# Selective state-space scan layer with block-quantized gated feed-forward and two normalizations

A Trainium2 kernel in raw Bass, and a series of changes to it. Each change is traced through the code, then its result is given.

The kernel splits the 4 x 1024 tokens into 8 units of 512 and pipelines them in `run`: in one step unit `a` is loaded and prepared, unit `s` is scanned, and unit `f` goes through residual, normalization and feed-forward. SP issues most loads, the copies from `parts` into `stack`, and the stores; PE transposes, replicates channels and sums states; ScalarE evacuates PSUM and evaluates functions; GpSimd multiplies the states by `c_rep`; VectorE runs the convolution, the scans, the block quantization and the normalization. Buffers such as `x_tok`, `x_feat`, `stack`, `b_rep`, `c_rep` and `y_out` exist twice, by unit parity. All ordering between engines comes from explicit semaphores that only count upward, with per-unit thresholds that `Unit.at` and `Unit.nth` compute from the unit number. A loop of 3 passes covers two steps per pass, with plain integers before and after it and values snapped from the loop register inside it.

## The inputs

The reference program's inputs, by name, type and shape:

~~~text
L0_attn_x: float32 [4, 1024, 128]
L0_attn_conv_w: float32 [3, 128]
L0_attn_W_bc: float32 [128, 32]
L0_attn_b_bc: float32 [32]
L0_attn_W_dt: float32 [128, 8]
L0_attn_b_dt: float32 [8]
L0_attn_W_dtp: float32 [8, 128]
L0_attn_b_dtp: float32 [128]
L0_attn_A_log: float32 [128, 16]
L0_attn_Dcoeff: float32 [128]
L0_ffn_w_gate: float32 [352, 128]
L0_ffn_w_up: float32 [352, 128]
L0_ffn_w_down: float32 [128, 352]
~~~

## The kernel

This version passes the check below.

~~~python
import concourse.bass as bass
from concourse import mybir
from contextlib import ExitStack
fp32 = mybir.dt.float32
bf16 = mybir.dt.bfloat16
u16 = mybir.dt.uint16
ALU = mybir.AluOpType
ACT = mybir.ActivationFunctionType
AX = mybir.AxisListType
BATCH, LENGTH, D = 4, 1024, 128
N = 16
RANK = 8
INNER = 352
UNIT = 512
UNITS = BATCH * LENGTH // UNIT
TILES = UNIT // 128
E = 128 // N
GROUPS = D // E
QUAD = 32
QUADS = D // QUAD
PARTS = 3
STACK = PARTS * QUAD
BLOCK = 16
CHUNKS = [(0, 128), (128, 128), (256, 96)]
EPS = 1e-5
GROUP_OF = [(k % QUADS) * (GROUPS // QUADS) + k // QUADS for k in range(GROUPS)]
PRODUCTS = 8
ODD_STATES = 4
EXPONENT, MAGIC = 0x7F80, 1.5 * 2.0 ** 22
TIE_DOWN = 1.0 - 2.0 ** -23
DVE_PREP, DVE_FFN, ACT_PREP = 3, 22, 2
class Unit:
    def __init__(self, first, pair=None, multiples=None):
        self.first, self.pair, self.multiples = first, pair, multiples
    def at(self, each, more=0):
        if self.pair is None:
            return self.first * each + more
        return self.multiples[2 * each] + (self.first * each + more)
    def nth(self, each, more=0):
        if self.pair is None:
            return self.first // 2 * each + more
        return self.multiples[each] + (self.first // 2 * each + more)
    def beyond(self, n):
        return self.first >= n
def run(engine, step, multiples):
    step(None, None, Unit(0), 1)
    step(Unit(0), None, Unit(1), 0)
    with engine.Fori(0, UNITS // 2 - 1) as pair:
        of_pair = {m: engine.snap(pair * m) for m in multiples}
        units = [Unit(n, pair, of_pair) for n in range(4)]
        step(units[1], units[0], units[2], 1)
        step(units[2], units[1], units[3], 0)
    step(Unit(UNITS - 1), Unit(UNITS - 2), None, 1)
    step(None, Unit(UNITS - 1), None, 0)
class Order:
    def __init__(self, engine, semaphore, per_unit):
        self.engine, self.semaphore, self.per_unit = engine, semaphore, per_unit
    def unit(self, u):
        self.u, self.n = u, 0
    def link(self, instruction, met=None):
        self.n += 1
        instruction.then_inc(self.semaphore, 1)
        value = self.u.at(self.per_unit, self.n)
        if met is not None:
            if self.u.pair is not None:
                self.engine.reg_mov(self.counted, value)
                value = self.engine.snap(self.counted)
            self.engine.wait_ge(met, 1)
        self.engine.wait_ge(self.semaphore, value)
def build(nc, x, conv_w, w_bc, b_bc, w_dt, b_dt, w_dtp, b_dtp, a_log, dcoeff, w_gate, w_up, w_down, out):
    x_tiles = x.rearrange("b (h q p) d -> (b h) p q d", p=128, q=TILES)
    out_tiles = out.rearrange("b (h q p) d -> (b h) p q d", p=128, q=TILES)
    x_rows = x.rearrange("b l d -> d (b l)")
    ctx = ExitStack()
    with ctx:
        ctx.enter_context(nc.allow_non_contiguous_dma(reason="small weights by column; one row of x per unit"))
        def sb(name, shape, dt=fp32):
            return ctx.enter_context(nc.sbuf_tensor(name, shape, dt))
        def pb(name, shape):
            return ctx.enter_context(nc.psum_tensor(name, shape, fp32))
        def sem(name):
            return ctx.enter_context(nc.semaphore(name))
        ident = sb("ident", [128, 128])
        spread = sb("spread", [STACK, GROUPS // QUADS, N, E], bf16)
        member = sb("member", [128, N, E])
        member_e = sb("member_e", [128, E])
        gather = sb("gather", [128, GROUPS // QUADS, QUAD])
        wbc = sb("wbc", [128, 2 * N])
        wbc_rep = sb("wbc_rep", [128, 2, N, E])
        bbc_rep = sb("bbc_rep", [128, 2])
        wdt = sb("wdt", [128, RANK])
        bdt = sb("bdt", [RANK, 1])
        wdtp = sb("wdtp", [RANK, 128])
        bdtp = sb("bdtp", [128, 1])
        alog = sb("alog", [128, GROUPS])
        aexp = sb("aexp", [128, GROUPS])
        aneg = sb("aneg", [128, GROUPS])
        taps = sb("taps", [128, 3])
        taps_half = sb("taps_half", [128, 3])
        dskip = sb("dskip", [128, 1])
        dskip1 = sb("dskip1", [128, 1])
        half = sb("half", [128, TILES])
        WCOLS = 2 * 3 * D + INNER
        wraw = sb("wraw", [128, WCOLS])
        wquant = sb("wquant", [128, WCOLS])
        gate_t = sb("gate_t", [128, INNER])
        up_t = sb("up_t", [128, INNER])
        down_t = sb("down_t", [128, 3, D])
        x_tok = [sb(f"x_tok{h}", [128, TILES, D]) for h in range(2)]
        x_feat = [sb(f"x_feat{h}", [128, UNIT + 2]) for h in range(2)]
        conv = [sb(f"conv{j}", [128, UNIT]) for j in range(3)]
        tanh_c = sb("tanh_c", [128, UNIT])
        u_feat = sb("u_feat", [128, UNIT])
        low = sb("low", [RANK, UNIT])
        z_abs = sb("z_abs", [128, UNIT])
        z_exp = sb("z_exp", [128, UNIT])
        z_log = sb("z_log", [128, UNIT])
        z_relu = sb("z_relu", [128, UNIT])
        dtx = sb("dtx", [128, 2, UNIT])
        rest = sb("rest", [128, 2, UNIT])
        parts = sb("parts", [128, PARTS, 2, UNIT], bf16)
        stack = [sb(f"stack{h}", [STACK, QUADS, 2, UNIT], bf16) for h in range(2)]
        b_rep = [sb(f"b_rep{h}", [128, UNIT]) for h in range(2)]
        c_rep = [sb(f"c_rep{h}", [128, UNIT]) for h in range(2)]
        db = [sb(f"db{j}", [128, UNIT]) for j in range(2)]
        states = [sb("states0", [128, GROUPS, UNIT]), sb("states1", [128, ODD_STATES, UNIT])]
        product = sb("product", [128, PRODUCTS, UNIT])
        r_feat = sb("r_feat", [128, UNIT])
        stats = sb("stats", [128, TILES, 6])
        moments = sb("moments", [128, TILES, 2])
        var_eps = sb("var_eps", [128, TILES])
        rstd = sb("rstd", [128, TILES])
        x1 = sb("x1", [128, TILES, D])
        xq = sb("xq", [128, TILES, D])
        xq_t = sb("xq_t", [128, UNIT])
        gate = sb("gate", [128, TILES, INNER])
        up = sb("up", [128, TILES, INNER])
        hidden = sb("hidden", [128, TILES, INNER])
        hq = sb("hq", [128, TILES, INNER])
        hq_t = sb("hq_t", [128, 3, UNIT])
        res2 = sb("res2", [128, TILES, D])
        y_out = [sb(f"y_out{h}", [128, TILES, D]) for h in range(2)]
        QMAX = TILES * INNER
        q_amax = sb("q_amax", [128, QMAX // BLOCK])
        q_scale = sb("q_scale", [128, QMAX // BLOCK])
        q_recip = sb("q_recip", [128, QMAX // BLOCK])
        q_inv = sb("q_inv", [128, QMAX // BLOCK])
        q_norm = sb("q_norm", [128, QMAX])
        q_power = sb("q_power", [128, QMAX], bf16)
        q_magic = sb("q_magic", [128, QMAX], bf16)
        q_sum = sb("q_sum", [128, QMAX])
        ps_decay = [pb(f"ps_decay{j}", [128, UNIT]) for j in range(2)]
        ps_dtx = [pb(f"ps_dtx{j}", [128, UNIT]) for j in range(2)]
        ps_y = pb("ps_y", [128, UNIT])
        ps_prep = pb("ps_prep", [128, UNIT])
        ps_f1 = pb("ps_f1", [128, 512])
        ps_f2 = pb("ps_f2", [128, 512])
        w_in = sem("w_in")
        masks = sem("masks")
        small = sem("small")
        decay_in = sem("decay_in")
        selectors = sem("selectors")
        setup_order = sem("setup_order")
        wq_ready = sem("wq_ready")
        wt_ready = sem("wt_ready")
        wt_taken = sem("wt_taken")
        edges = sem("edges")
        x_in = [sem(f"x_in{h}") for h in range(2)]
        halo_in = [sem(f"halo_in{h}") for h in range(2)]
        prep_mm = sem("prep_mm")
        prep_evac = sem("prep_evac")
        conv_done = sem("conv_done")
        tanh_done = sem("tanh_done")
        u_done = sem("u_done")
        abs_done = sem("abs_done")
        relu_done = sem("relu_done")
        log_done = sem("log_done")
        dtx_done = sem("dtx_done")
        part_done = sem("part_done")
        rest_done = sem("rest_done")
        parts_done = sem("parts_done")
        stacked = sem("stacked")
        prep_order = sem("prep_order")
        act_order = sem("act_order")
        dt_rep = sem("dt_rep")
        dtx_rep = sem("dtx_rep")
        decay_done = sem("decay_done")
        db_done = sem("db_done")
        scan_done = sem("scan_done")
        product_done = sem("product_done")
        sum_done = sem("sum_done")
        res_done = sem("res_done")
        ffn_mm = sem("ffn_mm")
        ffn_evac = sem("ffn_evac")
        gate_evac = sem("gate_evac")
        up_evac = sem("up_evac")
        var_done = sem("var_done")
        rstd_done = sem("rstd_done")
        x1_done = sem("x1_done")
        xq_done = sem("xq_done")
        silu_done = sem("silu_done")
        hidden_done = sem("hidden_done")
        hq_done = sem("hq_done")
        res2_done = sem("res2_done")
        y_done = sem("y_done")
        stored = [sem(f"stored{h}") for h in range(2)]
        ffn_order = sem("ffn_order")
        block = ctx.enter_context(nc.Block())
        @block.sync
        def _(sp):
            for dst, src in (
                (wbc[:], w_bc), (wdt[:], w_dt), (wdtp[:], w_dtp),
                (bdt[:], b_dt.rearrange("(p a) -> p a", a=1)),
                (bdtp[:], b_dtp.rearrange("(p a) -> p a", a=1)),
                (dskip[:], dcoeff.rearrange("(p a) -> p a", a=1)),
                (taps[:], conv_w.rearrange("k d -> d k")),
            ):
                sp.dma_start(dst, src).then_inc(w_in, 16)
            for j in range(3):
                rows = CHUNKS[j][1]
                for i, w in enumerate((w_gate, w_up)):
                    sp.dma_start(wraw[0:rows, (i * 3 + j) * D:(i * 3 + j + 1) * D],
                                 w[CHUNKS[j][0]:CHUNKS[j][0] + rows, :]).then_inc(w_in, 16)
            sp.dma_start(wraw[:, 6 * D:6 * D + INNER], w_down).then_inc(w_in, 16)
            def load(a, o):
                unit = sp.snap(a.at(1))
                row = sp.snap(a.at(UNIT, -1 if o else UNIT))
                res_before = sp.snap(a.at(1, -1))
                if a.beyond(2):
                    sp.wait_ge(prep_mm, a.at(5, -2 * 5 + 1))
                sp.dma_start(x_tok[o][:], x_tiles[bass.ds(unit, 1)].rearrange("a p q d -> (a p) q d")).then_inc(x_in[o], 16)
                if a.beyond(2):
                    sp.wait_ge(res_done, res_before)
                halo = x_feat[1][:, 0:1] if o else x_feat[0][:, UNIT + 1:UNIT + 2]
                sp.dma_start(halo, x_rows[:, bass.ds(row, 1)]).then_inc(halo_in[o], 16)
            def restack(a, o):
                sp.wait_ge(parts_done, a.at(1, 1))
                for c in range(PARTS):
                    for q in range(QUADS):
                        sp.dma_start(stack[o][c * QUAD:(c + 1) * QUAD, q, :, :],
                                     parts[q * QUAD:(q + 1) * QUAD, c, :, :]).then_inc(stacked, 16)
            def step(s, f, a, p):
                if a is not None:
                    load(a, 1 - p)
                    restack(a, 1 - p)
                if f is not None:
                    unit = sp.snap(f.at(1))
                    sp.wait_ge(y_done, f.at(1, 1))
                    sp.dma_start(out_tiles[bass.ds(unit, 1)].rearrange("a p q d -> (a p) q d"), y_out[1 - p][:]).then_inc(stored[1 - p], 16)
            run(sp, step, (2, 10, 2 * GROUPS, 2 * UNIT))
            for h in range(2):
                sp.wait_ge(stored[h], 16 * (UNITS // 2))
        @block.scalar
        def _(act):
            a_view = a_log.rearrange("(g e) n -> e n g", e=E)
            b_view = b_bc.rearrange("(k n) -> n k", k=2)
            for e in range(E):
                act.dma_start(alog[e:128:E, :], a_view[e]).then_inc(decay_in, 16)
                act.dma_start(bbc_rep[e:128:E, :], b_view).then_inc(decay_in, 16)
            act.wait_ge(decay_in, 16 * 2 * E)
            nc.scalar.activation(aexp[:], alog[:], ACT.Exp).then_inc(small, 1)
            act.wait_ge(small, 1)
            nc.scalar.activation(aneg[:], aexp[:], ACT.Copy, scale=-1.0).then_inc(small, 1)
            act.wait_ge(wt_ready, 1)
            nc.scalar.activation(gate_t[:], ps_f1[:, 0:INNER], ACT.Copy).then_inc(wt_taken, 1)
            act.wait_ge(wt_ready, 2)
            nc.scalar.activation(up_t[:], ps_f2[:, 0:INNER], ACT.Copy).then_inc(wt_taken, 1)
            act.wait_ge(wt_ready, 3)
            for j, (_, rows) in enumerate(CHUNKS):
                nc.scalar.activation(down_t[0:rows, j, :], ps_prep[0:rows, j * D:(j + 1) * D],
                                     ACT.Copy).then_inc(wt_taken, 1)
            order = Order(act, act_order, ACT_PREP)
            def decay(s, k):
                act.wait_ge(dt_rep, s.at(GROUPS, k + 1))
                g = GROUP_OF[k]
                nc.scalar.activation(ps_decay[k % 2][:], ps_decay[k % 2][:], ACT.Exp,
                                     scale=aneg[:, g:g + 1]).then_inc(decay_done, 1)
            def prep(a, o, slot):
                if slot == 1:
                    act.wait_ge(prep_mm, a.at(5, 1))
                    if a.beyond(2):
                        act.wait_ge(res_done, a.at(1, -1))
                    nc.scalar.activation(x_feat[o][:, 1:UNIT + 1], ps_prep[:], ACT.Copy).then_inc(prep_evac, 1)
                if slot == 4:
                    act.wait_ge(conv_done, a.at(1, 1))
                    nc.scalar.activation(tanh_c[:], conv[2][:], ACT.Tanh).then_inc(tanh_done, 1)
                if slot == 6:
                    act.wait_ge(prep_mm, a.at(5, 2))
                    nc.scalar.activation(low[:], ps_prep[0:RANK, :], ACT.Identity,
                                         bias=bdt[:]).then_inc(prep_evac, 1)
                if slot == 8:
                    act.wait_ge(prep_mm, a.at(5, 3))
                    nc.scalar.activation(z_abs[:], ps_prep[:], ACT.Abs, bias=bdtp[:]).then_inc(abs_done, 1)
                    act.wait_ge(abs_done, a.at(1, 1))
                    order.unit(a)
                    order.link(nc.scalar.activation(z_exp[:], z_abs[:], ACT.Exp, scale=-1.0))
                    if a.beyond(1):
                        act.wait_ge(dtx_done, a.at(1))
                    order.link(nc.scalar.activation(z_log[:], z_exp[:], ACT.Ln, bias=1.0))
                    assert order.n == ACT_PREP
                if slot == 9:
                    act.wait_ge(prep_mm, a.at(5, 4))
                    if a.beyond(2):
                        act.wait_ge(db_done, a.at(GROUPS, -GROUPS))
                    nc.scalar.activation(b_rep[o][:], ps_prep[:], ACT.Identity,
                                         bias=bbc_rep[:, 0:1]).then_inc(prep_evac, 1)
                if slot == 10:
                    act.wait_ge(prep_mm, a.at(5, 5))
                    if a.beyond(2):
                        act.wait_ge(product_done, a.at(GROUPS, -GROUPS))
                    nc.scalar.activation(c_rep[o][:], ps_prep[:], ACT.Identity,
                                         bias=bbc_rep[:, 1:2]).then_inc(prep_evac, 1)
                if slot == 11:
                    act.wait_ge(dtx_done, a.at(1, 1))
                    if a.beyond(1):
                        act.wait_ge(stacked, a.at(16 * PARTS * QUADS))
                    nc.scalar.activation(parts[:, 0], dtx[:], ACT.Copy).then_inc(part_done, 1)
                if slot == 13:
                    act.wait_ge(rest_done, a.at(1, 1))
                    nc.scalar.activation(parts[:, 1], rest[:], ACT.Copy).then_inc(part_done, 1)
            def ffn(f, slot):
                if slot == 6:
                    act.wait_ge(ffn_mm, f.at(10, 2))
                    nc.scalar.activation(xq_t[:], ps_f1[:], ACT.Copy).then_inc(ffn_evac, 1)
                if slot == 7:
                    if f.beyond(1):
                        act.wait_ge(hidden_done, f.at(1))
                    for i in range(TILES):
                        act.wait_ge(ffn_mm, f.at(10, 3 + i))
                        nc.scalar.activation(gate[:, i, :], ps_f1[:, 0:INNER], ACT.Copy).then_inc(gate_evac, 1)
                        nc.scalar.activation(up[:, i, :], ps_f2[:, 0:INNER], ACT.Copy).then_inc(up_evac, 1)
                if slot == 8:
                    act.wait_ge(gate_evac, f.at(TILES, TILES))
                    nc.scalar.activation(gate[:], gate[:], ACT.Silu).then_inc(silu_done, 1)
                if slot == 13:
                    for j, (_, rows) in enumerate(CHUNKS):
                        act.wait_ge(ffn_mm, f.at(10, 7 + j))
                        nc.scalar.activation(hq_t[0:rows, j, :], (ps_f2 if j == 1 else ps_f1)[0:rows, :],
                                             ACT.Copy).then_inc(ffn_evac, 1)
            def step(s, f, a, p):
                for k in range(GROUPS):
                    if s is not None:
                        decay(s, k)
                    if a is not None:
                        prep(a, 1 - p, k)
                    if f is not None:
                        ffn(f, k)
            run(act, step, (2, 2 * ACT_PREP, 2 * TILES, 10, 20, 2 * GROUPS, 32 * PARTS * QUADS))
        @block.gpsimd
        def _(pool):
            nc.gpsimd.memset(ident[:], 0.0).then_inc(masks, 1)
            nc.gpsimd.memset(spread[:], 0.0).then_inc(masks, 1)
            nc.gpsimd.memset(member[:], 0.0).then_inc(masks, 1)
            nc.gpsimd.memset(half[:], -0.5).then_inc(masks, 1)
            pool.wait_ge(masks, 4)
            nc.gpsimd.affine_select(out=ident[:], in_=ident[:], compare_op=ALU.not_equal, fill=1.0, base=0,
                                    pattern=[[-1, 128]], channel_multiplier=1).then_inc(masks, 1)
            nc.gpsimd.affine_select(out=member[:], in_=member[:], compare_op=ALU.not_equal, fill=1.0, base=0,
                                    pattern=[[-E, N], [-1, E]], channel_multiplier=1).then_inc(masks, 1)
            for c in range(PARTS):
                pool.wait_ge(masks, 6 + c)
                nc.gpsimd.affine_select(out=spread[:], in_=spread[:], compare_op=ALU.not_equal, fill=1.0,
                                        base=-QUAD * c, pattern=[[-E, GROUPS // QUADS], [0, N], [-1, E]],
                                        channel_multiplier=1).then_inc(masks, 1)
            def times_c(s, k, p):
                pool.wait_ge(scan_done, s.at(GROUPS, k + 1))
                if k == 0:
                    pool.wait_ge(prep_evac, s.at(4, 4))
                if k % QUADS == 0 and (s.beyond(1) or k >= PRODUCTS):
                    pool.wait_ge(sum_done, s.at(GROUPS // QUADS, (k - PRODUCTS) // QUADS + 1))
                state = states[p][:, k % states[p].shape[1], :]
                nc.gpsimd.tensor_tensor(product[:, k % PRODUCTS, :], state, c_rep[p][:],
                                        ALU.mult).then_inc(product_done, 1)
            def power(f, n):
                pool.wait_ge(var_done, f.at(2, n + 1))
                nc.gpsimd.tensor_tensor(rstd[:], var_eps[:], half[:], ALU.pow).then_inc(rstd_done, 1)
            def ffn(f, slot):
                if slot == 3:
                    power(f, 0)
                if slot == 9:
                    pool.wait_ge(up_evac, f.at(TILES, TILES))
                    pool.wait_ge(silu_done, f.at(1, 1))
                    if f.beyond(1):
                        pool.wait_ge(hq_done, f.at(1))
                    nc.gpsimd.tensor_tensor(hidden[:], gate[:], up[:], ALU.mult).then_inc(hidden_done, 1)
                if slot == 14:
                    power(f, 1)
            def step(s, f, a, p):
                for k in range(GROUPS):
                    if s is not None:
                        times_c(s, k, p)
                    if f is not None:
                        ffn(f, k)
            run(pool, step, (2, 4, 8, 2 * GROUPS))
        @block.vector
        def _(dve):
            def quantize(src, dst, width, link):
                blocks = width // BLOCK
                def blocked(t):
                    return t.rearrange("p (b k) -> p b k", k=BLOCK)
                def spread_out(t):
                    return t.rearrange("p (b a) -> p b a", a=1).broadcast_to([128, blocks, BLOCK])
                link(nc.vector.tensor_reduce(out=q_amax[:, 0:blocks], in_=blocked(src), axis=AX.X, op=ALU.max,
                                             apply_absolute_value=True))
                link(nc.vector.tensor_scalar(q_scale[:, 0:blocks], q_amax[:, 0:blocks], 1.0 / 6.0, 1e-12,
                                             ALU.mult, ALU.max))
                link(nc.vector.reciprocal(q_recip[:, 0:blocks], q_scale[:, 0:blocks]))
                link(nc.vector.tensor_scalar(q_inv[:, 0:blocks], q_recip[:, 0:blocks], TIE_DOWN, None, ALU.mult))
                link(nc.vector.tensor_tensor(blocked(q_norm[:, 0:width]), blocked(src),
                                             spread_out(q_inv[:, 0:blocks]), ALU.mult))
                high = q_norm[:, 0:width].bitcast(u16).rearrange("p (w two) -> p w two", two=2)[:, :, 1]
                link(nc.vector.tensor_scalar(q_power[:, 0:width].bitcast(u16), high, EXPONENT, None,
                                             ALU.bitwise_and))
                link(nc.vector.tensor_scalar(q_magic[:, 0:width], q_power[:, 0:width], 1.0, MAGIC,
                                             ALU.max, ALU.mult))
                link(nc.vector.tensor_tensor(q_sum[:, 0:width], q_norm[:, 0:width], q_magic[:, 0:width], ALU.add))
                link(nc.vector.tensor_tensor(q_norm[:, 0:width], q_sum[:, 0:width], q_magic[:, 0:width],
                                             ALU.subtract))
                return nc.vector.tensor_tensor(blocked(dst), blocked(q_norm[:, 0:width]),
                                               spread_out(q_scale[:, 0:blocks]), ALU.mult)
            setup = Order(dve, setup_order, 0)
            setup.unit(Unit(0))
            nc.vector.memset(wraw[96:128, 2 * D:3 * D], 0.0)
            nc.vector.memset(wraw[96:128, 5 * D:6 * D], 0.0)
            nc.vector.memset(x_feat[0][:, 0:1], 0.0)
            setup.link(nc.vector.memset(x_feat[1][:, UNIT + 1:UNIT + 2], 0.0))
            dve.wait_ge(w_in, 16 * 14)
            for i in range(2):
                nc.vector.tensor_copy(
                    wbc_rep[:, i], wbc[:, i * N:(i + 1) * N].rearrange("p (n a) -> p n a", a=1)
                    .broadcast_to([128, N, E]))
            nc.vector.tensor_scalar(dskip1[:], dskip[:], 1.0, None, ALU.add)
            nc.vector.tensor_scalar(taps_half[:], taps[:], 0.5, None, ALU.mult)
            dve.wait_ge(masks, 9)
            setup.link(nc.vector.tensor_reduce(out=member_e[:], in_=member[:].rearrange("p n e -> p e n"),
                                               axis=AX.X, op=ALU.add))
            setup.link(nc.vector.memset(gather[:], 0.0))
            for j in range(GROUPS // QUADS):
                last = nc.vector.tensor_copy(gather[:, j, j * E:(j + 1) * E], member_e[:])
            last.then_inc(selectors, 1)
            quantize(wraw[:], wquant[:], WCOLS, setup.link).then_inc(wq_ready, 1)
            dve.wait_ge(wq_ready, 1)
            order_p = Order(dve, prep_order, DVE_PREP)
            order_f = Order(dve, ffn_order, DVE_FFN)
            order_f.counted = dve.alloc_register("counted")
            def scan(s, k, p):
                j = k % 2
                if k == 0:
                    dve.wait_ge(prep_evac, s.at(4, 3))
                dve.wait_ge(dtx_rep, s.at(GROUPS, k + 1))
                nc.vector.tensor_tensor(db[j][:], ps_dtx[j][:], b_rep[p][:], ALU.mult).then_inc(db_done, 1)
                if p == 1 and k >= ODD_STATES:
                    dve.wait_ge(product_done, s.at(GROUPS, k - ODD_STATES + 1))
                elif s.beyond(2):
                    dve.wait_ge(product_done, s.at(GROUPS, k - 2 * GROUPS + (GROUPS if p else 0) + 1))
                dve.wait_ge(decay_done, s.at(GROUPS, k + 1))
                dve.wait_ge(db_done, s.at(GROUPS, k + 1))
                nc.vector.tensor_tensor_scan(
                    out=states[p][:, k % states[p].shape[1], :], data0=ps_decay[j][:], data1=db[j][:],
                    initial=states[0][:, k, UNIT - 1:UNIT] if p else 0.0,
                    op0=ALU.mult, op1=ALU.add).then_inc(scan_done, 1)
            def prep(a, o, slot):
                link = order_p.link
                xf = x_feat[o]
                if slot == 2:
                    order_p.unit(a)
                    dve.wait_ge(prep_evac, a.at(4, 1))
                    dve.wait_ge(halo_in[o], a.nth(16, 16))
                    link(nc.vector.tensor_scalar(conv[0][:], xf[:, 0:UNIT], taps_half[:, 0:1], None, ALU.mult))
                    link(nc.vector.scalar_tensor_tensor(
                        out=conv[1][:], in0=xf[:, 1:UNIT + 1], scalar=taps_half[:, 1:2],
                        in1=conv[0][:], op0=ALU.mult, op1=ALU.add))
                    nc.vector.scalar_tensor_tensor(
                        out=conv[2][:], in0=xf[:, 2:UNIT + 2], scalar=taps_half[:, 2:3],
                        in1=conv[1][:], op0=ALU.mult, op1=ALU.add).then_inc(conv_done, 1)
                if slot == 5:
                    dve.wait_ge(tanh_done, a.at(1, 1))
                    if a.beyond(1):
                        dve.wait_ge(prep_mm, a.at(5))
                    nc.vector.scalar_tensor_tensor(
                        out=u_feat[:], in0=tanh_c[:], scalar=1.0, in1=conv[2][:],
                        op0=ALU.add, op1=ALU.mult).then_inc(u_done, 1)
                if slot == 8:
                    dve.wait_ge(abs_done, a.at(1, 1))
                    nc.vector.tensor_scalar(z_relu[:], ps_prep[:], bdtp[:], 0.0,
                                            ALU.add, ALU.max).then_inc(relu_done, 1)
                if slot == 10:
                    dve.wait_ge(relu_done, a.at(1, 1))
                    dve.wait_ge(act_order, a.at(ACT_PREP, 2))
                    if a.beyond(1):
                        dve.wait_ge(parts_done, a.at(1))
                    link(nc.vector.tensor_tensor(dtx[:, 0, :], z_relu[:], z_log[:], ALU.add))
                    assert order_p.n == DVE_PREP
                    nc.vector.tensor_tensor(dtx[:, 1, :], dtx[:, 0, :], xf[:, 1:UNIT + 1],
                                            ALU.mult).then_inc(dtx_done, 1)
                if slot == 12:
                    dve.wait_ge(part_done, a.at(2, 1))
                    nc.vector.tensor_tensor(rest[:], dtx[:], parts[:, 0], ALU.subtract).then_inc(rest_done, 1)
                if slot == 14:
                    dve.wait_ge(part_done, a.at(2, 2))
                    nc.vector.tensor_tensor(parts[:, 2], rest[:], parts[:, 1], ALU.subtract).then_inc(parts_done, 1)
            def norm_stats(src):
                for i in range(TILES):
                    last = nc.vector.bn_stats(stats[:, i, :], src[:, i, :])
                order_f.link(last, wq_ready)
                for i in range(TILES):
                    last = nc.vector.bn_aggr(moments[:, i, :], stats[:, i, :])
                order_f.link(last)
                nc.vector.tensor_scalar(var_eps[:], moments[:, :, 1], EPS, None, ALU.add).then_inc(var_done, 1)
            def norm_apply(f, src, dst, n):
                dve.wait_ge(rstd_done, f.at(2, n + 1))
                for i in range(TILES):
                    last = nc.vector.tensor_scalar(dst[:, i, :], src[:, i, :], moments[:, i, 0:1], rstd[:, i:i + 1],
                                                   ALU.subtract, ALU.mult)
                return last
            def ffn(f, o, slot):
                r_tok = ps_f1[:, :].rearrange("p (q d) -> p q d", q=TILES)
                o_tok = ps_f2[:, :].rearrange("p (q d) -> p q d", q=TILES)
                if slot == 1:
                    order_f.unit(f)
                    dve.wait_ge(sum_done, f.at(GROUPS // QUADS, GROUPS // QUADS))
                    nc.vector.scalar_tensor_tensor(
                        out=r_feat[:], in0=x_feat[o][:, 1:UNIT + 1], scalar=dskip1[:], in1=ps_y[:],
                        op0=ALU.mult, op1=ALU.add).then_inc(res_done, 1)
                if slot == 3:
                    dve.wait_ge(ffn_mm, f.at(10, 1))
                    norm_stats(r_tok)
                if slot == 4:
                    norm_apply(f, r_tok, x1, 0).then_inc(x1_done, 1)
                    dve.wait_ge(x1_done, f.at(1, 1))
                    if f.beyond(1):
                        dve.wait_ge(hq_done, f.at(1))
                    quantize(x1[:].rearrange("p q d -> p (q d)"), xq[:].rearrange("p q d -> p (q d)"),
                             TILES * D, order_f.link).then_inc(xq_done, 1)
                if slot == 11:
                    dve.wait_ge(hidden_done, f.at(1, 1))
                    dve.wait_ge(xq_done, f.at(1, 1))
                    quantize(hidden[:].rearrange("p q d -> p (q d)"), hq[:].rearrange("p q d -> p (q d)"),
                             TILES * INNER, order_f.link).then_inc(hq_done, 1)
                if slot == 14:
                    dve.wait_ge(ffn_mm, f.at(10, 10))
                    nc.vector.tensor_tensor(res2[:], o_tok, x1[:], ALU.add).then_inc(res2_done, 1)
                    dve.wait_ge(res2_done, f.at(1, 1))
                    norm_stats(res2)
                    assert order_f.n == DVE_FFN, order_f.n
                if slot == 15:
                    if f.beyond(2):
                        dve.wait_ge(stored[o], f.nth(16))
                    norm_apply(f, res2, y_out[o], 1).then_inc(y_done, 1)
            def step(s, f, a, p):
                for k in range(GROUPS):
                    if s is not None:
                        scan(s, k, p)
                    if f is not None:
                        ffn(f, 1 - p, k)
                    if a is not None:
                        prep(a, 1 - p, k)
            run(dve, step, sorted({2, 4, 8, 10, 16, 20, 2 * GROUPS, 2 * DVE_PREP, 2 * DVE_FFN, 2 * ACT_PREP}))
        @block.tensor
        def _(pe):
            pe.wait_ge(masks, 9)
            pe.wait_ge(wq_ready, 1)
            for i, bank in enumerate((ps_f1, ps_f2)):
                for j, (start, rows) in enumerate(CHUNKS):
                    last = nc.tensor.transpose(bank[:, start:start + rows],
                                               wquant[0:rows, (i * 3 + j) * D:(i * 3 + j + 1) * D],
                                               ident[0:rows, 0:rows])
                last.then_inc(wt_ready, 1)
            for j, (start, rows) in enumerate(CHUNKS):
                last = nc.tensor.transpose(ps_prep[0:rows, j * D:(j + 1) * D],
                                           wquant[:, 6 * D + start:6 * D + start + rows], ident[:])
            last.then_inc(wt_ready, 1)
            pe.wait_ge(wt_taken, 5)
            pe.wait_ge(selectors, 1)
            def replicate(s, k, p):
                j, g = k % 2, GROUP_OF[k]
                q, within = g // (GROUPS // QUADS), g % (GROUPS // QUADS)
                if k == 0:
                    pe.wait_ge(stacked, s.at(16 * PARTS * QUADS, 16 * PARTS * QUADS))
                if s.beyond(1) or k >= 2:
                    pe.wait_ge(scan_done, s.at(GROUPS, k - 1))
                nc.tensor.matmul(ps_decay[j][:], spread[:, within], stack[p][:, q, 0, :],
                                 start=True, stop=True).then_inc(dt_rep, 1)
                if s.beyond(1) or k >= 2:
                    pe.wait_ge(db_done, s.at(GROUPS, k - 1))
                nc.tensor.matmul(ps_dtx[j][:], spread[:, within], stack[p][:, q, 1, :],
                                 start=True, stop=True).then_inc(dtx_rep, 1)
            def sum_states(s, m):
                if m == 0 and s.beyond(1):
                    pe.wait_ge(res_done, s.at(1))
                pe.wait_ge(product_done, s.at(GROUPS, (m + 1) * QUADS))
                for q in range(QUADS):
                    last = nc.tensor.matmul(ps_y[q * QUAD:(q + 1) * QUAD, :], gather[:, m],
                                            product[:, (m * QUADS + q) % PRODUCTS, :],
                                            start=(m == 0), stop=(m == GROUPS // QUADS - 1))
                last.then_inc(sum_done, 1)
            def prep(a, o, slot):
                if slot == 1:
                    pe.wait_ge(x_in[o], a.nth(16, 16))
                    if a.beyond(1):
                        pe.wait_ge(prep_evac, a.at(4))
                    for i in range(TILES):
                        last = nc.tensor.transpose(ps_prep[:, i * 128:(i + 1) * 128], x_tok[o][:, i, :], ident[:])
                    last.then_inc(prep_mm, 1)
                if slot == 6:
                    pe.wait_ge(u_done, a.at(1, 1))
                    pe.wait_ge(prep_evac, a.at(4, 1))
                    nc.tensor.matmul(ps_prep[0:RANK, :], wdt[:], u_feat[:], start=True, stop=True).then_inc(prep_mm, 1)
                if slot == 7:
                    pe.wait_ge(prep_evac, a.at(4, 2))
                    nc.tensor.matmul(ps_prep[:], wdtp[:], low[:], start=True, stop=True).then_inc(prep_mm, 1)
                if slot in (9, 10):
                    i = slot - 9
                    if i == 0:
                        pe.wait_ge(relu_done, a.at(1, 1))
                    else:
                        pe.wait_ge(prep_evac, a.at(4, 3))
                    nc.tensor.matmul(ps_prep[:], wbc_rep[:, i], u_feat[:], start=True, stop=True).then_inc(prep_mm, 1)
            def ffn(f, slot):
                if slot == 3:
                    pe.wait_ge(res_done, f.at(1, 1))
                    if f.beyond(1):
                        pe.wait_ge(ffn_evac, f.at(4))
                    for i in range(TILES):
                        last = nc.tensor.transpose(ps_f1[:, i * D:(i + 1) * D], r_feat[:, i * 128:(i + 1) * 128],
                                                   ident[:])
                    last.then_inc(ffn_mm, 1)
                if slot == 6:
                    pe.wait_ge(x1_done, f.at(1, 1))
                    pe.wait_ge(xq_done, f.at(1, 1))
                    for i in range(TILES):
                        last = nc.tensor.transpose(ps_f1[:, i * 128:(i + 1) * 128], xq[:, i, :], ident[:])
                    last.then_inc(ffn_mm, 1)
                if slot == 7:
                    pe.wait_ge(ffn_evac, f.at(4, 1))
                    if f.beyond(1):
                        pe.wait_ge(res2_done, f.at(1))
                    for i in range(TILES):
                        if i:
                            pe.wait_ge(gate_evac, f.at(TILES, i))
                        nc.tensor.matmul(ps_f1[:, 0:INNER], xq_t[:, i * 128:(i + 1) * 128], gate_t[:],
                                         start=True, stop=True)
                        if i:
                            pe.wait_ge(up_evac, f.at(TILES, i))
                        nc.tensor.matmul(ps_f2[:, 0:INNER], xq_t[:, i * 128:(i + 1) * 128], up_t[:],
                                         start=True, stop=True).then_inc(ffn_mm, 1)
                if slot == 13:
                    pe.wait_ge(hq_done, f.at(1, 1))
                    pe.wait_ge(up_evac, f.at(TILES, TILES))
                    for j, (start, rows) in enumerate(CHUNKS):
                        if j == 2:
                            pe.wait_ge(ffn_evac, f.at(4, 2))
                        bank = ps_f2 if j == 1 else ps_f1
                        for i in range(TILES):
                            last = nc.tensor.transpose(bank[0:rows, i * 128:(i + 1) * 128],
                                                       hq[:, i, start:start + rows], ident[:])
                        last.then_inc(ffn_mm, 1)
                if slot == 14:
                    pe.wait_ge(ffn_evac, f.at(4, 4))
                    for i in range(TILES):
                        for j, (_, rows) in enumerate(CHUNKS):
                            last = nc.tensor.matmul(ps_f2[:, i * D:(i + 1) * D], hq_t[0:rows, j, i * 128:(i + 1) * 128],
                                                    down_t[0:rows, j, :], start=(j == 0), stop=(j == 2))
                    last.then_inc(ffn_mm, 1)
            def step(s, f, a, p):
                for k in range(GROUPS):
                    if s is not None:
                        replicate(s, k, p)
                        if k % QUADS == 1 and k > QUADS:
                            sum_states(s, k // QUADS - 1)
                    if k == 0 and f is not None:
                        sum_states(f, GROUPS // QUADS - 1)
                    if a is not None:
                        prep(a, 1 - p, k)
                    if f is not None:
                        ffn(f, k)
            run(pe, step, sorted({2, 8, 10, 16, 20, 2 * GROUPS, 32 * PARTS * QUADS}))
_INS = ['L0_attn_x', 'L0_attn_conv_w', 'L0_attn_W_bc', 'L0_attn_b_bc', 'L0_attn_W_dt', 'L0_attn_b_dt',
        'L0_attn_W_dtp', 'L0_attn_b_dtp', 'L0_attn_A_log', 'L0_attn_Dcoeff', 'L0_ffn_w_gate', 'L0_ffn_w_up',
        'L0_ffn_w_down']
def kernel(**inputs):
    import numpy as _np
    import concourse.bacc as _bacc
    from concourse.bass_utils import run_bass_kernel_spmd as _run
    nc = _bacc.Bacc("TRN2", target_bir_lowering=False, num_devices=1)
    arrays, args = {}, []
    for name in _INS:
        a = _np.ascontiguousarray(inputs[name])
        arrays[f"in_{name}"] = a
        args.append(nc.dram_tensor(f"in_{name}", a.shape, mybir.dt.from_np(a.dtype), kind="ExternalInput").ap())
    args.append(nc.dram_tensor("out_0", (BATCH, LENGTH, D), fp32, kind="ExternalOutput").ap())
    build(nc, *args)
    r = _run(nc, [arrays], core_ids=[0])
    return r.results[0]["out_0"]
~~~

## The check

Each version is built for the chip and then run in the instruction-level simulator with its race detector on. The run must end, and the outputs must be finite and agree with the reference within bounds. A version can fail by a data race (a PSUM bank conflict among them), a semaphore race, a deadlock, NaN or inf, wrong values, a read of memory that it has not written, or a refusal by the build. The simulator fills memory that was never written with NaN and refuses most reads of bytes that still belong to an earlier tile.

## Change 1, to the kernel above

~~~diff
--- before.py
+++ after.py
@@ -57,16 +57,10 @@
         self.engine, self.semaphore, self.per_unit = engine, semaphore, per_unit
     def unit(self, u):
         self.u, self.n = u, 0
-    def link(self, instruction, met=None):
+    def link(self, instruction):
         self.n += 1
         instruction.then_inc(self.semaphore, 1)
-        value = self.u.at(self.per_unit, self.n)
-        if met is not None:
-            if self.u.pair is not None:
-                self.engine.reg_mov(self.counted, value)
-                value = self.engine.snap(self.counted)
-            self.engine.wait_ge(met, 1)
-        self.engine.wait_ge(self.semaphore, value)
+        self.engine.wait_ge(self.semaphore, self.u.at(self.per_unit, self.n))
 def build(nc, x, conv_w, w_bc, b_bc, w_dt, b_dt, w_dtp, b_dtp, a_log, dcoeff, w_gate, w_up, w_down, out):
     x_tiles = x.rearrange("b (h q p) d -> (b h) p q d", p=128, q=TILES)
     out_tiles = out.rearrange("b (h q p) d -> (b h) p q d", p=128, q=TILES)
@@ -147,7 +141,7 @@
         q_inv = sb("q_inv", [128, QMAX // BLOCK])
         q_norm = sb("q_norm", [128, QMAX])
         q_power = sb("q_power", [128, QMAX], bf16)
-        q_magic = sb("q_magic", [128, QMAX], bf16)
+        q_poweric = sb("q_poweric", [128, QMAX], bf16)
         q_sum = sb("q_sum", [128, QMAX])
         ps_decay = [pb(f"ps_decay{j}", [128, UNIT]) for j in range(2)]
         ps_dtx = [pb(f"ps_dtx{j}", [128, UNIT]) for j in range(2)]
@@ -244,9 +238,8 @@
                     load(a, 1 - p)
                     restack(a, 1 - p)
                 if f is not None:
-                    unit = sp.snap(f.at(1))
                     sp.wait_ge(y_done, f.at(1, 1))
-                    sp.dma_start(out_tiles[bass.ds(unit, 1)].rearrange("a p q d -> (a p) q d"), y_out[1 - p][:]).then_inc(stored[1 - p], 16)
+                    sp.dma_start(out_tiles[bass.ds(f.at(1), 1)].rearrange("a p q d -> (a p) q d"), y_out[1 - p][:]).then_inc(stored[1 - p], 16)
             run(sp, step, (2, 10, 2 * GROUPS, 2 * UNIT))
             for h in range(2):
                 sp.wait_ge(stored[h], 16 * (UNITS // 2))
@@ -411,10 +404,10 @@
                 high = q_norm[:, 0:width].bitcast(u16).rearrange("p (w two) -> p w two", two=2)[:, :, 1]
                 link(nc.vector.tensor_scalar(q_power[:, 0:width].bitcast(u16), high, EXPONENT, None,
                                              ALU.bitwise_and))
-                link(nc.vector.tensor_scalar(q_magic[:, 0:width], q_power[:, 0:width], 1.0, MAGIC,
+                link(nc.vector.tensor_scalar(q_poweric[:, 0:width], q_power[:, 0:width], 1.0, MAGIC,
                                              ALU.max, ALU.mult))
-                link(nc.vector.tensor_tensor(q_sum[:, 0:width], q_norm[:, 0:width], q_magic[:, 0:width], ALU.add))
-                link(nc.vector.tensor_tensor(q_norm[:, 0:width], q_sum[:, 0:width], q_magic[:, 0:width],
+                link(nc.vector.tensor_tensor(q_sum[:, 0:width], q_norm[:, 0:width], q_poweric[:, 0:width], ALU.add))
+                link(nc.vector.tensor_tensor(q_norm[:, 0:width], q_sum[:, 0:width], q_poweric[:, 0:width],
                                              ALU.subtract))
                 return nc.vector.tensor_tensor(blocked(dst), blocked(q_norm[:, 0:width]),
                                                spread_out(q_scale[:, 0:blocks]), ALU.mult)
@@ -442,7 +435,6 @@
             dve.wait_ge(wq_ready, 1)
             order_p = Order(dve, prep_order, DVE_PREP)
             order_f = Order(dve, ffn_order, DVE_FFN)
-            order_f.counted = dve.alloc_register("counted")
             def scan(s, k, p):
                 j = k % 2
                 if k == 0:
@@ -502,7 +494,7 @@
             def norm_stats(src):
                 for i in range(TILES):
                     last = nc.vector.bn_stats(stats[:, i, :], src[:, i, :])
-                order_f.link(last, wq_ready)
+                order_f.link(last)
                 for i in range(TILES):
                     last = nc.vector.bn_aggr(moments[:, i, :], stats[:, i, :])
                 order_f.link(last)
~~~

The change drops `link`'s `met` argument with the `counted` register and the repeated `wq_ready` wait in `norm_stats`, renames `q_magic` to `q_poweric`, and passes `f.at(1)` directly to the output store. Two things are to be checked: whether `norm_stats` stays ordered after the setup `quantize` without that wait, and whether the store still starts after its `y_done` wait and addresses the unit's tile.

`met` has one caller, `order_f.link(last, wq_ready)`. `wq_ready` rises once, on the last instruction of the setup `quantize`, and VectorE executes `dve.wait_ge(wq_ready, 1)` before `order_f` is made. Every `norm_stats` is issued behind that wait, and nothing lowers the count. What stays in `link` is, for `order_f`, a wait for `u.at(22, n)`, which is 22u + n. One unit makes 2 + 9 + 9 + 2 = 22 links, so threshold and increments agree. The renamed buffer keeps its shape and dtype, and its one write and two reads are renamed with it.

`sp.wait_ge(y_done, f.at(1, 1))` stands in front of the store on SP, whose sequencer satisfies a wait before it dispatches the DMA. VectorE raises `y_done` once per unit, on the last write of `y_out`. In the loop `f.at(1)` is `multiples[2]` plus 0 or 1, and `multiples[2]` is snapped at the top of each of 3 passes: units 0 to 5. After the loop it is 6 and 7. Each unit's tile is stored once, after its wait.

Verdict: it passes the check.

Result: the version passed the check.

## Change 2, to the kernel above

~~~diff
--- before.py
+++ after.py
@@ -234,7 +234,10 @@
                 halo = x_feat[1][:, 0:1] if o else x_feat[0][:, UNIT + 1:UNIT + 2]
                 sp.dma_start(halo, x_rows[:, bass.ds(row, 1)]).then_inc(halo_in[o], 16)
             def restack(a, o):
-                sp.wait_ge(parts_done, a.at(1, 1))
+                all_parts = sp.snap(a.at(1, 1))
+                if a.beyond(2):
+                    sp.wait_ge(dtx_rep, a.at(GROUPS, -GROUPS))
+                sp.wait_ge(parts_done, all_parts)
                 for c in range(PARTS):
                     for q in range(QUADS):
                         sp.dma_start(stack[o][c * QUAD:(c + 1) * QUAD, q, :, :],
~~~

The change makes `restack` snap its `parts_done` threshold first and, from the third unit on, wait for `dtx_rep` before the copies into `stack`. Two things are to be checked: whether `a.at(GROUPS, -GROUPS)` is a count that PE reaches without needing this `restack`, and whether `all_parts` holds the current unit's `parts_done` threshold on every pass of the loop.

For unit a the new threshold is 16a - 16 = 16(a - 1). `replicate` raises `dtx_rep` 16 times per unit, so this count is full when PE has finished unit a - 2, the previous reader of `stack[o]`. Before `restack(a)`, SP has already waited in `load(a)` for `res_done` >= a - 1. VectorE makes that increment in `ffn` slot 1 for unit a - 2. One step earlier in its queue stands `scan` of unit a - 2 at k = 15, which waited for `dtx_rep` >= 16(a - 1). The count therefore exists when SP arrives, and it rests on the copies of units up to a - 2, never on those of unit a.

`sp.snap(a.at(1, 1))` stands inside the loop body, so each pass evaluates it again from `of_pair`, itself snapped at the top of the pass. With pair 0 to 2 and `first` 2 or 3 it gives 3 to 8, which is unit number plus one; before the loop it is 1 and 2. `parts_done` rises once per unit. Nothing rewrites `all_parts` between the snap and its wait.

Verdict: it passes the check.

Result: the version passed the check.

## Change 3, to the kernel above

~~~diff
--- before.py
+++ after.py
@@ -223,17 +223,19 @@
                                  w[CHUNKS[j][0]:CHUNKS[j][0] + rows, :]).then_inc(w_in, 16)
             sp.dma_start(wraw[:, 6 * D:6 * D + INNER], w_down).then_inc(w_in, 16)
             def load(a, o):
-                unit = sp.snap(a.at(1))
-                row = sp.snap(a.at(UNIT, -1 if o else UNIT))
-                res_before = sp.snap(a.at(1, -1))
                 if a.beyond(2):
                     sp.wait_ge(prep_mm, a.at(5, -2 * 5 + 1))
-                sp.dma_start(x_tok[o][:], x_tiles[bass.ds(unit, 1)].rearrange("a p q d -> (a p) q d")).then_inc(x_in[o], 16)
+                sp.dma_start(x_tok[o][:], x_tiles[bass.ds(a.at(1), 1)].rearrange("a p q d -> (a p) q d")).then_inc(x_in[o], 16)
                 if a.beyond(2):
-                    sp.wait_ge(res_done, res_before)
-                halo = x_feat[1][:, 0:1] if o else x_feat[0][:, UNIT + 1:UNIT + 2]
+                    sp.wait_ge(res_done, a.at(1, -1))
+                if o == 0:
+                    halo, row = x_feat[0][:, UNIT + 1:UNIT + 2], a.at(UNIT, UNIT)
+                else:
+                    halo, row = x_feat[1][:, 0:1], a.at(UNIT, -1)
                 sp.dma_start(halo, x_rows[:, bass.ds(row, 1)]).then_inc(halo_in[o], 16)
             def restack(a, o):
+                if a.beyond(2):
+                    sp.wait_ge(dtx_rep, a.at(GROUPS, -GROUPS))
                 sp.wait_ge(parts_done, a.at(1, 1))
                 for c in range(PARTS):
                     for q in range(QUADS):
~~~

The change removes the snapped values from `load`, computing tile, row and `res_done` threshold at their uses, and adds a `dtx_rep` wait to `restack`. Two things are to be checked: whether each `load` transfer keeps its address and its ordering after the `prep_mm` or `res_done` wait, and whether the `dtx_rep` count is reachable before `stack[o]` is refilled.

In `load`, `a.at(1)` is the unit number. The row is 512u + 512 for `o == 0` and 512u - 1 otherwise, the formulas that `row` carried before; the largest is 3584, inside the 4096 rows. SP's `multiples` hold 2 and 1024, which these expressions index, and both are snapped anew at the top of each pass. The `x_tok` transfer still follows the wait for `prep_mm` >= 5(a - 2) + 1, raised by the last transpose that reads `x_tok[o]` for unit a - 2. The halo transfer still follows the wait for `res_done` >= a - 1, which VectorE raises after the convolution of unit a - 2 has read the halo columns. SP meets each wait before dispatching the DMA behind it.

The `dtx_rep` threshold is 16(a - 1), reached when PE finishes unit a - 2. The `res_done` wait just passed already implies it: VectorE raised that count after `scan` of unit a - 2 at k = 15 had waited for the same `dtx_rep` value. No copy of unit a is needed, so SP goes on to `parts_done`.

Verdict: it passes the check.

Result: the version passed the check.

## Change 4, to the kernel above

~~~diff
--- before.py
+++ after.py
@@ -73,7 +73,6 @@
     x_rows = x.rearrange("b l d -> d (b l)")
     ctx = ExitStack()
     with ctx:
-        ctx.enter_context(nc.allow_non_contiguous_dma(reason="small weights by column; one row of x per unit"))
         def sb(name, shape, dt=fp32):
             return ctx.enter_context(nc.sbuf_tensor(name, shape, dt))
         def pb(name, shape):
@@ -135,6 +134,7 @@
         xq_t = sb("xq_t", [128, UNIT])
         gate = sb("gate", [128, TILES, INNER])
         up = sb("up", [128, TILES, INNER])
+        gate_silu = sb("gate_silu", [128, TILES, INNER])
         hidden = sb("hidden", [128, TILES, INNER])
         hq = sb("hq", [128, TILES, INNER])
         hq_t = sb("hq_t", [128, 3, UNIT])
~~~

The change removes the `nc.allow_non_contiguous_dma` context and allocates a further SBUF tensor, `gate_silu`, which no instruction uses. Two things are to be checked: whether the build accepts the strided transfers into `taps`, `alog`, `bbc_rep` and the `x_feat` halo columns without that context, and whether all SBUF tensors together with `gate_silu` fit in a partition's usable bytes.

The removed context covered every block. `taps` is loaded from `conv_w.rearrange("k d -> d k")`, whose last dimension steps 128 elements, and `alog` and `bbc_rep` read strided views too. By its name the context is what admits such transfers, so the `taps` transfer may be a fault of its own. It would be met only when the sync block is traced, after every `sb` call.

Allocation therefore decides first. Bytes per partition in order: 4,544 up to `half`; 13,312 from `wraw` to `down_t`; 28,688 from `x_tok` to `z_relu`; 30,720 for `dtx`, `rest`, `parts` and `stack`; 69,632 from `b_rep` to `product`; 8,352 from `r_feat` to `xq_t`; 28,160 for `gate`, `up`, `gate_silu`, `hidden` and `hq`; 12,288 from `hq_t` to `y_out`; 12,672 from `q_amax` to `q_magic`. The sum is 208,368.

The Trainium skill, "SBUF — State Buffer", leaves about 208 KiB, 212,992 bytes, after the 16 KiB of DMA scratch. At most 4,624 remain, and `q_sum` needs 1408 x 4 = 5,632. The build stops at `q_sum`.

Verdict: the build refuses it.

Result: the version was refused by the build.

~~~text
AssertionError: ran out of SBUF while allocating tensor q_sum (dt.float32[128, 1408]); need 5632B, have 4192B (base=225152, top=229344)
  line 692, in kernel: build(nc, *args)
  line 151, in build: q_sum = sb("q_sum", [128, QMAX])
  line 77, in sb: return ctx.enter_context(nc.sbuf_tensor(name, shape, dt))
~~~

## Change 5, on top of change 2

~~~diff
--- before.py
+++ after.py
@@ -57,16 +57,10 @@
         self.engine, self.semaphore, self.per_unit = engine, semaphore, per_unit
     def unit(self, u):
         self.u, self.n = u, 0
-    def link(self, instruction, met=None):
+    def link(self, instruction):
         self.n += 1
         instruction.then_inc(self.semaphore, 1)
-        value = self.u.at(self.per_unit, self.n)
-        if met is not None:
-            if self.u.pair is not None:
-                self.engine.reg_mov(self.counted, value)
-                value = self.engine.snap(self.counted)
-            self.engine.wait_ge(met, 1)
-        self.engine.wait_ge(self.semaphore, value)
+        self.engine.wait_ge(self.semaphore, self.u.at(self.per_unit, self.n))
 def build(nc, x, conv_w, w_bc, b_bc, w_dt, b_dt, w_dtp, b_dtp, a_log, dcoeff, w_gate, w_up, w_down, out):
     x_tiles = x.rearrange("b (h q p) d -> (b h) p q d", p=128, q=TILES)
     out_tiles = out.rearrange("b (h q p) d -> (b h) p q d", p=128, q=TILES)
@@ -445,7 +439,6 @@
             dve.wait_ge(wq_ready, 1)
             order_p = Order(dve, prep_order, DVE_PREP)
             order_f = Order(dve, ffn_order, DVE_FFN)
-            order_f.counted = dve.alloc_register("counted")
             def scan(s, k, p):
                 j = k % 2
                 if k == 0:
@@ -505,7 +498,8 @@
             def norm_stats(src):
                 for i in range(TILES):
                     last = nc.vector.bn_stats(stats[:, i, :], src[:, i, :])
-                order_f.link(last, wq_ready)
+                dve.wait_ge(wq_ready, 1)
+                order_f.link(last)
                 for i in range(TILES):
                     last = nc.vector.bn_aggr(moments[:, i, :], stats[:, i, :])
                 order_f.link(last)
~~~

The change removes `link`'s `met` argument and the `counted` register, and places the `wq_ready` wait in `norm_stats` directly before `order_f.link(last)`. Two things are to be checked: whether the `ffn_order` threshold computed after that wait equals the increments made so far in every unit, and whether `bn_aggr` still starts only after all `bn_stats` writes to `stats` are complete.

`order_f.unit(f)` sets `n` to 0 in slot 1 of each unit. The links then count 2 in the first `norm_stats`, 9 in each of two `quantize` calls and 2 in the second `norm_stats`: 22, as the assert on `DVE_FFN` demands. The threshold is 22u + n, built from `multiples[44]`, which VectorE's `run` supplies for every pass. Earlier units contributed 22u increments, so the first call waits for 22u + 1 and the second, in slot 14, for 22u + 21. The `wq_ready` wait ahead of it changes no count; VectorE passed that value during setup and nothing lowers it.

The four `bn_stats` write separate rows of `stats`, and `link` attaches the increment to the fourth, the object in `last`, although a wait was emitted after it. The `ffn_order` wait then holds `bn_aggr` until the fourth completes. The Trainium skill, "VectorE: DVE Perf Modes", says a semaphore or one intervening VectorE instruction removes the stale read. The fourth has the semaphore, and each earlier one stands ahead of it in VectorE's in-order queue, so the same increment covers it. All of `stats` is in place when `bn_aggr` starts.

Verdict: it passes the check.

Result: the version passed the check.

## Change 6, on top of change 5

~~~diff
--- before.py
+++ after.py
@@ -228,10 +228,7 @@
                 halo = x_feat[1][:, 0:1] if o else x_feat[0][:, UNIT + 1:UNIT + 2]
                 sp.dma_start(halo, x_rows[:, bass.ds(row, 1)]).then_inc(halo_in[o], 16)
             def restack(a, o):
-                all_parts = sp.snap(a.at(1, 1))
-                if a.beyond(2):
-                    sp.wait_ge(dtx_rep, a.at(GROUPS, -GROUPS))
-                sp.wait_ge(parts_done, all_parts)
+                sp.wait_ge(parts_done, a.at(1, 1))
                 for c in range(PARTS):
                     for q in range(QUADS):
                         sp.dma_start(stack[o][c * QUAD:(c + 1) * QUAD, q, :, :],
~~~

The change removes the `dtx_rep` wait and the snapped threshold from `restack`, leaving the `parts_done` wait alone before the copies into `stack`. Two things are to be checked: whether `parts_done` for a unit implies that PE has finished reading `stack[o]` for the unit two earlier, and whether the unsnapped `a.at(1, 1)` gives the right threshold on every loop pass.

PE reads `stack[o]` for unit a - 2 in `replicate`, with 16 pairs of matmuls; the second of each pair raises `dtx_rep`. Matmuls complete in program order, so `dtx_rep` = 16(a - 1) means that all 32 reads are over. VectorE waits for exactly that count in `scan` of unit a - 2 at k = 15, `s.at(GROUPS, k + 1)`. The `parts_done` increment of unit a comes from slot 14 of the following step, later in the same VectorE stream. It cannot happen until the wait has been met. `sp.wait_ge(parts_done, a.at(1, 1))` thus carries the end of the old reads to SP, and the copies overwrite `stack[o]` only afterwards.

In the loop `a.at(1, 1)` is `multiples[2]` + `first` + 1. `multiples[2]` is `engine.snap(pair * m)`, taken at the top of each pass, so pair 0 to 2 with `first` 2 and 3 gives 3 to 8. The two units before the loop use 1 and 2. `parts_done` rises once per unit, so each threshold names the current unit, whose `parts[:, 2]` is then written.

Verdict: it passes the check.

Result: the version passed the check.

## Change 7, on top of change 1

~~~diff
--- before.py
+++ after.py
@@ -129,6 +129,7 @@
         xq_t = sb("xq_t", [128, UNIT])
         gate = sb("gate", [128, TILES, INNER])
         up = sb("up", [128, TILES, INNER])
+        gate_silu = sb("gate_silu", [128, TILES, INNER])
         hidden = sb("hidden", [128, TILES, INNER])
         hq = sb("hq", [128, TILES, INNER])
         hq_t = sb("hq_t", [128, 3, UNIT])
@@ -217,17 +218,19 @@
                                  w[CHUNKS[j][0]:CHUNKS[j][0] + rows, :]).then_inc(w_in, 16)
             sp.dma_start(wraw[:, 6 * D:6 * D + INNER], w_down).then_inc(w_in, 16)
             def load(a, o):
-                unit = sp.snap(a.at(1))
-                row = sp.snap(a.at(UNIT, -1 if o else UNIT))
-                res_before = sp.snap(a.at(1, -1))
                 if a.beyond(2):
                     sp.wait_ge(prep_mm, a.at(5, -2 * 5 + 1))
-                sp.dma_start(x_tok[o][:], x_tiles[bass.ds(unit, 1)].rearrange("a p q d -> (a p) q d")).then_inc(x_in[o], 16)
+                sp.dma_start(x_tok[o][:], x_tiles[bass.ds(a.at(1), 1)].rearrange("a p q d -> (a p) q d")).then_inc(x_in[o], 16)
                 if a.beyond(2):
-                    sp.wait_ge(res_done, res_before)
-                halo = x_feat[1][:, 0:1] if o else x_feat[0][:, UNIT + 1:UNIT + 2]
+                    sp.wait_ge(res_done, a.at(1, -1))
+                if o == 0:
+                    halo, row = x_feat[0][:, UNIT + 1:UNIT + 2], a.at(UNIT, UNIT)
+                else:
+                    halo, row = x_feat[1][:, 0:1], a.at(UNIT, -1)
                 sp.dma_start(halo, x_rows[:, bass.ds(row, 1)]).then_inc(halo_in[o], 16)
             def restack(a, o):
+                if a.beyond(2):
+                    sp.wait_ge(dtx_rep, a.at(GROUPS, -GROUPS))
                 sp.wait_ge(parts_done, a.at(1, 1))
                 for c in range(PARTS):
                     for q in range(QUADS):
~~~

The change allocates an unused SBUF tensor `gate_silu`, computes `load`'s addresses and `res_done` threshold at their uses instead of snapping them, and adds a `dtx_rep` wait to `restack`. Two things are to be checked: whether the SBUF tensors including `gate_silu` fit in a partition's usable bytes, and whether `load`'s transfers keep their addresses and their ordering after the `prep_mm` and `res_done` waits.

`gate_silu` has shape [128, 4, 352] in fp32: 5,632 bytes per partition, reserved whether or not an instruction uses it. Counted in order, the tensors take 4,544 bytes up to `half`, 13,312 from `wraw` to `down_t`, 28,688 from `x_tok` to `z_relu`, 30,720 from `dtx` to `stack`, 69,632 from `b_rep` to `product`, and 8,352 from `r_feat` to `xq_t`. Then come 28,160 from `gate` to `hq` with `gate_silu` among them, 12,288 from `hq_t` to `y_out`, and 12,672 from `q_amax` to `q_poweric`: 208,368 in all.

The Trainium skill, "SBUF — State Buffer", gives 224 KiB per partition less 16 KiB of DMA scratch, about 208 KiB. At most about 4,600 are left for `q_sum`, the last SBUF tensor, which needs 1408 x 4 = 5,632. That allocation cannot be made.

The `load` lines hold: tile u, rows 512u + 512 and 512u - 1, and threshold a - 1 are the former values, and each transfer still stands behind its wait. They are traced only after the allocations, so the build ends at `q_sum` before reaching them.

Verdict: the build refuses it.

Result: the version was refused by the build.

~~~text
AssertionError: ran out of SBUF while allocating tensor q_sum (dt.float32[128, 1408]); need 5632B, have 4192B (base=225152, top=229344)
  line 687, in kernel: build(nc, *args)
  line 146, in build: q_sum = sb("q_sum", [128, QMAX])
  line 72, in sb: return ctx.enter_context(nc.sbuf_tensor(name, shape, dt))
~~~

## Change 8, on top of change 1

~~~diff
--- before.py
+++ after.py
@@ -217,17 +217,19 @@
                                  w[CHUNKS[j][0]:CHUNKS[j][0] + rows, :]).then_inc(w_in, 16)
             sp.dma_start(wraw[:, 6 * D:6 * D + INNER], w_down).then_inc(w_in, 16)
             def load(a, o):
-                unit = sp.snap(a.at(1))
-                row = sp.snap(a.at(UNIT, -1 if o else UNIT))
-                res_before = sp.snap(a.at(1, -1))
                 if a.beyond(2):
                     sp.wait_ge(prep_mm, a.at(5, -2 * 5 + 1))
-                sp.dma_start(x_tok[o][:], x_tiles[bass.ds(unit, 1)].rearrange("a p q d -> (a p) q d")).then_inc(x_in[o], 16)
+                sp.dma_start(x_tok[o][:], x_tiles[bass.ds(a.at(1), 1)].rearrange("a p q d -> (a p) q d")).then_inc(x_in[o], 16)
                 if a.beyond(2):
-                    sp.wait_ge(res_done, res_before)
-                halo = x_feat[1][:, 0:1] if o else x_feat[0][:, UNIT + 1:UNIT + 2]
+                    sp.wait_ge(res_done, a.at(1, -1))
+                if o == 0:
+                    halo, row = x_feat[0][:, UNIT + 1:UNIT + 2], a.at(UNIT, UNIT)
+                else:
+                    halo, row = x_feat[1][:, 0:1], a.at(UNIT, -1)
                 sp.dma_start(halo, x_rows[:, bass.ds(row, 1)]).then_inc(halo_in[o], 16)
             def restack(a, o):
+                if a.beyond(2):
+                    sp.wait_ge(dtx_rep, a.at(GROUPS, -GROUPS))
                 sp.wait_ge(parts_done, a.at(1, 1))
                 for c in range(PARTS):
                     for q in range(QUADS):
~~~

The change computes `load`'s tile index, halo row and `res_done` threshold where they are used instead of snapping them beforehand, and adds a `dtx_rep` wait to `restack`. Two things are to be checked: whether the halo transfer into `x_feat` takes the same row and stays after its `res_done` wait, and whether the `dtx_rep` threshold is reachable without this unit's `stack` copies.

For `o == 0` the halo goes into column 513 of `x_feat[0]` from row `a.at(UNIT, UNIT)`, which is 512u + 512. For `o == 1` it goes into column 0 of `x_feat[1]` from row 512u - 1. The replaced lines chose the same columns and the same two offsets. Inside the loop the expression uses `multiples[1024]`, snapped at the top of each pass. `sp.wait_ge(res_done, a.at(1, -1))` stands between the `x_tok` transfer and the halo transfer on SP, so the halo is dispatched only after unit a - 2 has made its `res_done` increment; the convolution of that unit, which read the halo column, lies earlier in VectorE's stream.

The `dtx_rep` threshold is 16(a - 1), the last increment of `replicate` for unit a - 2. That `replicate` waits for `stacked` >= 192(a - 1): 12 copies of 16 for each of units 0 to a - 2. SP issued all of those in earlier steps. The `scan_done` and `db_done` counts it also needs belong to units up to a - 2. No edge leads back to the copies of unit a, so the wait ends.

Verdict: it passes the check.

Result: the version passed the check.
